# A change to a kernel

A Trainium2 kernel in raw Bass. Each change is traced through the code before it is run; then its result is given, and at the end why.

## The inputs

From the reference program:

~~~python
kernel_name = 'mk_cond_resid_d4_seqx_r4_8e9143'
~~~

The reference program's inputs, by name, type and shape:

~~~text
x: float32 [16, 256, 256]
itok_B_0_7: int32 [16]
condB_zX: float32 [16]
condB_zY: float32 [16]
condB_zR: float32 [16]
fside_BxSxS_0: float32 [16, 256, 256]
itok_B_18_1004: int32 [16]
itok_B_0_2: int32 [16]
L0_cond_weight: float32 [8, 256, 256]
L0_cond_bias: float32 [8, 256]
L2_cond_Wq: float32 [256, 256]
L2_cond_bq: float32 [256]
L2_cond_Wk: float32 [256, 256]
L2_cond_bk: float32 [256]
L2_cond_Wv: float32 [256, 256]
L2_cond_bv: float32 [256]
L2_cond_Wo: float32 [256, 256]
L2_cond_bo: float32 [256]
L2_cond_b_prev: float32 [1, 1, 256]
L2_cond_b_self: float32 [1, 1, 256]
L3_cond_wi: float32 [5, 256, 1024]
L3_cond_wo: float32 [5, 1024, 256]
L3_cond_swi: float32 [2, 256, 1024]
L3_cond_swo: float32 [2, 1024, 256]
L3_cond_g1: float32 [768, 256]
L3_cond_g2: float32 [256, 3]
~~~

## The kernel

This version passes the check below. Parts that the changes do not touch are left out, as marked.

~~~python
from contextlib import ExitStack
import numpy as np
import concourse.bass as bass
from concourse import mybir
ALU = mybir.AluOpType
ACT = mybir.ActivationFunctionType
F32 = mybir.dt.float32
F32R = mybir.dt.float32r
BF16 = mybir.dt.bfloat16
F16 = mybir.dt.float16
I32 = mybir.dt.int32
AX_X = mybir.AxisListType.X
P = 128
B = 16
S = 256
D = 256
C = D // P
H = 16
DH = D // H
SCALE = 1.0 / DH ** 0.5
HALF = H // 2
F = 1024
FC = F // P
NE = 3
CHOSEN = 2
# ... lines 26 to 35 stand in the diff
NU = len(USES)
assert NU % 2 == 0
# ... lines 38 to 49 stand in the diff
DVE_LATER = {"H2": "S1", "H3": "S5", "H4": "S9", "H5": "S13", "H6": "mT", "aT": "relu"}
AFTER = {name: rest.split() for name, rest in STEP}
FRONT = ATTENTION[FIRST_HALF:] + EARLY + ATTENTION[:FIRST_HALF]
# ... lines 53 to 57 left out
LAGS = (EARLY + ATTENTION[:FIRST_HALF] + ["x_parts", "w_parts", "s_parts", "x1_parts", "x2_parts", "react", "self"],
        ATTENTION[FIRST_HALF:] + ["half", "norm", "pvend", "att", "aT", "wo", "x3_parts"]
        + [x for stage in ATTENTION[:FIRST_HALF] for x in AFTER.get(stage, []) if x not in ("sum", "self", "store")])
# ... lines 61 to 67 stand in the diff
    for name in names:
        if not isinstance(i, int) or 0 <= i - LAG[name] < B:
            yield name, i - LAG[name]
NPROB = 3
BEHIND = 3
DVE_PARTS = [h for h in range(H) if h % 2]
# ... lines 74 to 80 stand in the diff
        return
    eng.wait_ge(sem, value)
def build(nc, x, side, seq_len, subject, label, z, w0, b0, wqkvo, vecs, wi, wo, swi, swo,
          g1, g2, consts, iota, out):
    with ExitStack() as ctx:
        def sb(name, shape, dt=F32):
            return ctx.enter_context(nc.sbuf_tensor(name, shape, dt))
        def bank(name):
            return ctx.enter_context(nc.psum_tensor(name, [P, 512], F32))
        def sem(name):
            return ctx.enter_context(nc.semaphore(name))
# ... lines 92 to 94 left out
        lin_hi = sb("lin_hi", [P, 4, C * D], F32R)
        lin_lo = sb("lin_lo", [P, 4, C * D], F32R)
        gate1 = sb("gate1", [P, NE * C, D])
# ... lines 98 to 104 stand in the diff
        len_f = sb("len_f", [B, 1])
        subject_sb = sb("subject_sb", [1, B], I32)
        label_sb = sb("label_sb", [1, B], I32)
# ... lines 108 to 111 left out
        z_sb = sb("z_sb", [P, 3])
        z_neg = sb("z_neg", [P, 1])
        z_mid = sb("z_mid", [P, 1])
        x1T = sb("x1T", [P, C, S])
        att = sb("att", [P, C, D])
        ak_hi = sb("ak_hi", [P, C, S], F32R)
        ak_lo = sb("ak_lo", [P, C, S], F32R)
        x_hi = sb("x_hi", [P, C, S], F32R)
        x_lo = sb("x_lo", [P, C, S], F32R)
        s_hi = sb("s_hi", [P, C, S], F32R)
        s_lo = sb("s_lo", [P, C, S], F32R)
        p_hi = sb("p_hi", [P, C, S], F32R)
        p_lo = sb("p_lo", [P, C, S], F32R)
        ksT = sb("ksT", [P, C, S])
        react = sb("react", [P, C, S])
        beside = sb("beside", [P, C, S])
        v_rest = beside
        q_full = sb("q_full", [P, C, S])
        x2b = sb("x2b", [P, C, S])
# ... lines 131 to 150 stand in the diff
        gate_h = sb("gate_h", [P, C, P])
        gate_s = sb("gate_s", [P, 12])
# ... lines 153 to 159 stand in the diff
        out_bank = [bank("out0"), bank("out1")]
        choice_in = sem("choice_in")
        consts_in = sem("consts_in")
        gate_in = sem("gate_in")
        lin_in = sem("lin_in")
        consts_set = sem("consts_set")
        bias_done = sem("bias_done")
        mask_set = sem("mask_set")
        rows_set = sem("rows_set")
# ... lines 169 to 174 left out
        raw_in = sem("raw_in")
        shared_in = [sem("shared_even_in"), sem("shared_odd_in")]
# ... lines 177 to 183 stand in the diff
        x1_split = sem("x1_split")
        beside_done = sem("beside_done")
# ... lines 186 to 188 left out
        q_split = sem("q_split")
# ... lines 190 to 194 left out
        q_placed = sem("q_placed")
        k_placed = sem("k_placed")
        mask_placed = sem("mask_placed")
        max_placed = sem("max_placed")
# ... lines 199 to 233 left out
        stored = sem("stored")
# ... lines 235 to 237 left out
        def front_psum(name):
            return front_bank[USE[name] % 2]
        def chunked(t):
            return t[:, :].rearrange("p (c t) -> p c t", c=C)
        def wait_filled(eng, i, name):
            wait(eng, filled, NU, i, USE[name] + 1)
        def wait_freed_dve(eng, i, name):
            wait(eng, freed_dve, len(DVE_ORDER), i, DVE_ORDER.index(name) + 1)
        def wait_freed_act(eng, i, name):
            wait(eng, freed_act, len(ACT_ORDER), i, ACT_ORDER.index(name) + 1)
# ... lines 248 to 261 left out
        def _(sp):
# ... lines 263 to 268 left out
            def load_w0(who):
                sp.dma_start(w0_raw[:, :, :], w0[bass.ds(who, 1)].rearrange("o (k p) f -> p (o k) f", p=P)).then_inc(w0_in, 16)
            def load_small(b, who):
                sp.dma_start(b0_sb[:, :], b0[bass.ds(who, 1)].rearrange("o p c -> (o p) c")).then_inc(small_in, 16)
                sp.dma_start(z_sb[:, :], z[bass.ds(b, 1)].to_broadcast([P, 3])).then_inc(small_in, 16)
            def load_wi(kind):
                sp.dma_start(raw[:, :].rearrange("p (k f) -> p k f", k=C),
                             wi[bass.ds(kind, 1)].rearrange("o (k p) f -> p (o k) f", p=P)).then_inc(raw_in, 16)
            def load_wo(kind):
                sp.dma_start(raw[:, :].rearrange("p (f d) -> p f d", d=D),
                             wo[bass.ds(kind, 1)].rearrange("o (f p) d -> p (o f) d", p=P)).then_inc(raw_in, 16)
            def load_shared(n):
                e, half, (_, at) = n // 4, n % 2, shared_piece(n)
                if n % 4 < 2:
                    sp.dma_start(raw[:, at], swi[e, half * P:(half + 1) * P]).then_inc(shared_in[half], 16)
                else:
# ... lines 285 to 328 stand in the diff
                    load_wi(kind)
                elif name == "wo_load":
                    kind = chooser(label_sb, i, wo.shape[0])
                    wait(sp, w_split, PARTS, i, SHARED + 1)
                    load_wo(kind)
                elif name == "store":
                    wait(sp, mixed, 1, i, 1)
                    sp.dma_start(out[bass.ds(i, 1)].rearrange("o (c p) t -> p (o c) t", p=P), e_out[:, CHOSEN, :, :]).then_inc(stored, 16)
# ... lines 337 to 340 left out
            load_small(0, chooser(subject_sb, 0, w0.shape[0]))
            load_s(0)
            sp.dma_start(vec[:, :, :], vecs).then_inc(consts_in, 16)
# ... lines 344 to 357 stand in the diff
            sp.wait_ge(lin_split, 4)
            load_shared(1)
            sp.dma_start(gate1[:, :, :], g1.rearrange("(k p) f -> p k f", p=P)).then_inc(gate_in, 16)
            sp.dma_start(gate2[:, :, :], g2.rearrange("(k p) f -> p k f", p=P)).then_inc(gate_in, 16)
            sp.wait_ge(choice_in, 32)
            sp.wait_ge(stored, 16)
            sp.wait_ge(rows_set, 2)
# ... lines 365 to 383 left out
        def _(pe):
# ... lines 385 to 415 left out
            def attend(i, h):
# ... lines 417 to 419 left out
                for t in range(C):
                    if h == HALF:
                        wait(pe, pv_freed, 2 * C, i, t + 1)
                    acc = pv_bank[t][:, (h % HALF) * VW:(h % HALF + 1) * VW]
                    for k in range(C):
                        at = k * S + t * P
# ... lines 426 to 429 left out
            def front(name, i):
# ... lines 431 to 442 left out
                psum = open_bank(i, name)
                if name == "x1":
                    wait(pe, in_split, 3, i, 2)
                    last = feature_major(psum, (p_hi, p_lo), x_hi, x_lo)
                elif name == "ks":
                    wait(pe, in_split, 3, i, 3)
                    last = feature_major(psum, linear(1), s_hi, s_lo)
                elif name == "q":
                    last = feature_major(psum, linear(0), s_hi, s_lo)
# ... lines 452 to 464 stand in the diff
                    wait(pe, x2_split, 1, i, 1)
                    last = feature_major(psum, linear(1), x_hi, x_lo)
                elif name == "vp":
                    last = token_major(psum, linear(2), x_hi, x_lo)
                elif name[0] == "S":
                    h = int(name[1:])
                    if h == 0:
# ... lines 472 to 481 stand in the diff
                        last = nc.tensor.transpose(psum[0:H, t * P:(t + 1) * P], s_max[:, t, :], ident[:, :])
# ... lines 483 to 493 stand in the diff
            def hidden(s, j):
                e = s // STEPS
                (hi, _), (lo, _) = expert_w(exp_hi, e), expert_w(exp_lo, e)
                if s == 0:
# ... lines 498 to 500 left out
                    pe.wait_ge(rows_set, 4)
# ... lines 502 to 506 left out
                for f in range(2):
                    at = (2 * (s % STEPS) + f) * P
# ... lines 509 to 527 left out
            def rest(name, j):
# ... lines 529 to 549 left out
            def bias_products():
                pe.wait_ge(lin_in, 64)
                pe.wait_ge(consts_in, 16 * 6)
                for c in range(C):
                    for k in range(C):
                        at = k * D + c * P
                        nc.tensor.matmul(pv_bank[0][:, c:c + 1], raw[:, at:at + P], vec[:, k, B_SELF:B_SELF + 1],
                                         start=(k == 0), stop=(k == C - 1))
                for c in range(C):
                    for k in range(C):
                        at = C * D + k * D + c * P
                        last = nc.tensor.matmul(pv_bank[0][:, 2 + 2 * c:4 + 2 * c], raw[:, at:at + P],
# ... lines 562 to 571 stand in the diff
                elif name == "vs":
                    pe.wait_ge(lin_split, 4)
# ... lines 574 to 586 left out
            for i in range(LAST, B + 2):
                for name, seq in in_turn(i):
# ... lines 589 to 610 stand in the diff
                    nc.scalar.activation(s_hi[:, :, :], s_raw[:, :, :], ACT.Copy).then_inc(in_hi, 1)
                elif name == "react":
                    wait_freed_dve(act, i, "x1")
                    nc.scalar.activation(react[:, :, :], x1T[:, :, :], ACT.Identity, bias=z_mid[:, :], scale=z_neg[:, :]
                                         ).then_inc(react_done, 1)
                elif name == "ks":
                    wait_filled(act, i, name)
                    psum = chunked(front_psum(name))
# ... lines 619 to 624 stand in the diff
                    psum = chunked(front_psum(name))
                    for c in range(C):
# ... lines 627 to 633 stand in the diff
                elif name == "x2_parts":
# ... lines 635 to 641 stand in the diff
                elif name == "vp":
                    wait_filled(act, i, name)
                    psum = chunked(front_psum(name))
# ... lines 645 to 662 left out
            def shared_hi_part(n):
                to, at = shared_piece(n)
                act.wait_ge(shared_in[n % 2], 16 * (n // 2 + 1))
                nc.scalar.activation(exp_hi[:, n // 4, to], raw[:, at], ACT.Copy).then_inc(shared_hi, 1)
            def chosen_hi_part(first, last, loaded, j):
                wait(act, raw_in, 32, j, 16 * loaded)
                at = first % (C * F)
                nc.scalar.activation(exp_hi[:, CHOSEN, first:last], raw[:, at:at + last - first], ACT.Copy).then_inc(chosen_hi, 1)
            def keep_output(e, j):
                wait(act, step_done, LSTEPS, j, (e + 1) * STEPS)
                if e == 0:
                    wait(act, stored, 16, j, 16)
                for c in range(C):
                    last = nc.scalar.activation(e_out[:, e, c, :], out_bank[c][:, 0:S], ACT.Copy)
                last.then_inc(e_out_done, 1)
# ... lines 678 to 684 stand in the diff
                    last.then_inc(att_hi_done, 1)
                elif name == "wi_part":
# ... lines 687 to 701 left out
                elif name == "x3_parts":
                    wait(act, x3_done, 1, j, 1)
                    nc.scalar.activation(x3_hi[:, :, :], x3T[:, :, :], ACT.Copy).then_inc(x3_hi_done, 1)
                elif name == "sum":
                    wait(act, gate_set, 1, j, 1)
                    for e in (0, 1):
                        n = 9 + (e + 1) % NE
                        nc.scalar.activation(e_out[:, e, :, :], e_out[:, e, :, :], ACT.Copy, scale=gate_s[:, n:n + 1]).then_inc(scaled, 1)
            def stage(name, seq):
                if name in USE or name in ("x_parts", "w_parts", "s_parts", "x1_parts", "x2_parts", "react"):
                    front(name, seq)
                else:
                    rest(name, seq)
            for i in range(FIRST):
                for name, seq in in_turn(i):
                    if seq == 0 and name == "ks":
                        act.wait_ge(consts_set, 3)
                    stage(name, seq)
                    if seq == 0 and name in SHARED_AT:
                        shared_hi_part(SHARED_AT.index(name))
# ... lines 722 to 728 left out
        def _(dve):
            link_sems = {"early": early_link, "attention": attention_link, "rest": rest_link}
            linked = dict.fromkeys(LINKS, 0)
            def link(ins, stretch, seq):
# ... lines 733 to 747 stand in the diff
                def rest_of(src, hi, lo):
                    return nc.vector.tensor_tensor(lo[:, :, :], src[:, :, :], hi[:, :, :].bitcast(F32), ALU.subtract)
                psum = chunked(front_psum(name)) if name in USE else None
                if name == "x_parts":
# ... lines 752 to 757 stand in the diff
                    for c in range(C):
                        last = nc.vector.scalar_tensor_tensor(x1T[:, c, :], psum[:, c, :], b0_sb[:, c:c + 1], x_raw[:, c, :],
                                                              ALU.add, ALU.add)
                    last.then_inc(freed_dve, 1)
                elif name == "x1_parts":
                    wait(dve, x1_hi, 1, i, 1)
                    rest_of(x1T, x_hi, x_lo).then_inc(x1_split, 1)
# ... lines 765 to 770 left out
                elif name == "lap":
                    wait_filled(dve, i, name)
                    nc.vector.scalar_tensor_tensor(react[:, :, :], psum, z_sb[:, 0:1], react[:, :, :],
                                                   ALU.mult, ALU.add).then_inc(freed_dve, 1)
                elif name == "x2_parts":
                    wait(dve, x2_hi, 1, i, 1)
                    rest_of(react, x_hi, x_lo).then_inc(x2_split, 1)
                elif name == "self":
# ... lines 779 to 785 stand in the diff
                        v = psum[:, t, :].rearrange("p (h d) -> p h d", d=DH)
                        first, second = (v_cols[:, t, :, n * DH:(n + 1) * DH] for n in range(2))
                        nc.vector.tensor_tensor(v_rest[:, t, :].rearrange("p (h d) -> p h d", d=DH), v, first, ALU.subtract)
                        last = nc.vector.tensor_tensor(second, v, first, ALU.subtract)
                    last.then_inc(freed_dve, 1)
                    for c in range(C):
                        nc.vector.tensor_scalar(x2b[:, c, :], react[:, c, :], vec[:, c, BO:BO + 1], None, ALU.add)
                elif name[0] == "S":
                    h = int(name[1:])
                    wait_filled(dve, i, name)
                    nc.vector.tensor_reduce(s_max[:, :, h:h + 1], psum, AX_X, ALU.max).then_inc(freed_dve, 1)
                    if h == H - 1:
# ... lines 798 to 800 left out
                        nc.vector.tensor_tensor(d_self[:, :, :], s_self[:, :, :], s_max[:, :, :], ALU.subtract
                                                ).then_inc(d_self_done, 1)
# ... lines 803 to 811 stand in the diff
                    if h >= NPROB:
                        wait(dve, pv_done, H, i, h - NPROB + 1)
                    linkf(nc.vector.tensor_copy(prob_hi[:, h % NPROB, :], prob[:, h % NPROB, :]))
                    nc.vector.tensor_tensor(prob_lo[:, h % NPROB, :], prob[:, h % NPROB, :], prob_hi[:, h % NPROB, :],
                                            ALU.subtract).then_inc(prob_split_dve, 1)
                if name in ("half", "att"):
                    half = 0 if name == "half" else 1
                    wait(dve, pv_done, H, i, HALF * (half + 1))
# ... lines 820 to 822 left out
                    for t in range(C):
# ... lines 824 to 826 left out
                        nc.vector.tensor_tensor(den[:, t, heads], sums[:, :, 3 * DH], p_self[:, t, heads], ALU.add).then_inc(pv_freed, 1)
# ... lines 828 to 841 left out
            def rest(name, j):
# ... lines 843 to 891 left out
                elif name == "mix":
# ... lines 893 to 895 left out
                    nc.vector.tensor_scalar(gate_s[:, 9:12], gate_s[:, 4:7], gate_s[:, 8:9], None, ALU.mult).then_inc(gate_set, 1)
# ... lines 897 to 906 left out
            def setup():
                dve.wait_ge(lin_in, 64)
                for n, w in enumerate(LIN_ORDER):
                    cols = slice(w * C * D, (w + 1) * C * D)
                    nc.vector.tensor_copy(lin_hi[:, w, :], raw[:, cols]).then_inc(lin_hi_done, 1)
                    dve.wait_ge(lin_hi_done, n + 1)
# ... lines 913 to 919 stand in the diff
                dve.wait_ge(bias_done, 1)
                nc.vector.tensor_tensor(ebias[:, 0, :], pv_bank[0][:, 0:2], vec[:, :, BQ], ALU.add)
                nc.vector.tensor_tensor(ebias[:, 1, :], pv_bank[0][:, 3:6:2], vec[:, :, BK], ALU.add)
                nc.vector.tensor_tensor(ebias[:, 2, :], pv_bank[0][:, 2:6:2], vec[:, :, BK], ALU.add).then_inc(consts_set, 1)
                dve.wait_ge(consts_set, 3)
# ... lines 925 to 931 left out
        def _(pool):
            def split_shared(n):
                to, at = shared_piece(n)
# ... lines 935 to 937 left out
            def split_chosen(first, last, n, j):
                wait(pool, chosen_hi, PARTS, j, n)
                at = first % (C * F)
                nc.gpsimd.tensor_tensor(exp_lo[:, CHOSEN, first:last], raw[:, at:at + last - first],
                                        exp_hi[:, CHOSEN, first:last].bitcast(F32), ALU.subtract).then_inc(w_split, 1)
            def stage(name, i):
                first = isinstance(i, int) and i == 0
# ... lines 945 to 949 left out
                elif name in ("x_parts", "w_parts", "s_parts"):
                    n = ("x_parts", "w_parts", "s_parts").index(name)
                    raw_part, hi, lo = ((x_raw, x_hi, x_lo), (w0_raw, p_hi, p_lo), (s_raw, s_hi, s_lo))[n]
                    wait(pool, in_hi, 3, i, n + 1)
                    nc.gpsimd.tensor_tensor(lo[:, :, :], raw_part[:, :, :], hi[:, :, :].bitcast(F32), ALU.subtract).then_inc(in_split, 1)
                elif name == "x1":
                    wait_freed_dve(pool, i, "x1")
                    nc.gpsimd.tensor_tensor(beside[:, :, 1:S - 1], x1T[:, :, 0:S - 2], x1T[:, :, 2:S], ALU.add)
# ... lines 958 to 967 stand in the diff
                    wait(pool, scaled, NE - 1, i, NE - 1)
                    wait(pool, chosen_added, 1, i, 1)
                    nc.gpsimd.tensor_tensor(y, y, e_out[:, 0, :, :], ALU.add).then_inc(mix_link, 1)
                    wait(pool, mix_link, 1, i, 1)
                    nc.gpsimd.tensor_tensor(y, y, e_out[:, 1, :, :], ALU.add).then_inc(mixed, 1)
                elif name == "vp":
                    wait_freed_dve(pool, i, "vp")
                    for t in range(C):
                        second, third = (v_cols[:, t, :, n * DH:(n + 1) * DH] for n in (1, 2))
                        last = nc.gpsimd.tensor_tensor(third, v_rest[:, t, :].rearrange("p (h d) -> p h d", d=DH), second, ALU.subtract)
                    last.then_inc(v_split, 1)
                elif name == "mT":
                    wait(pool, p_self_done, 1, i, 1)
                    own = v_self[:, :, :].rearrange("p t (h d) -> p (t h) d", d=DH)
                    nc.gpsimd.tensor_tensor(own, own, p_self[:, :, :].rearrange("p t h -> p (t h)").unsqueeze(2).to_broadcast([P, C * H, DH]),
                                            ALU.mult).then_inc(own_done, 1)
                elif name[0] == "E" and int(name[1:]) not in DVE_PARTS:
                    h = int(name[1:])
                    wait_freed_act(pool, i, name)
                    nc.gpsimd.tensor_tensor(prob_lo[:, h % NPROB, :], prob[:, h % NPROB, :], prob_hi[:, h % NPROB, :],
# ... lines 988 to 995 stand in the diff
            for i in range(FIRST):
# ... lines 997 to 1004 left out
def kernel(**inputs):
# ... lines 1006 to 1044 stand in the diff
~~~

## The check

Each version is built for the chip and then run in the instruction-level simulator with its race detector on. The run must end, and the outputs must be finite and agree with the reference within bounds. A version can fail by a data race, a semaphore race, a deadlock, NaN or inf, wrong values, a read of memory that it has not written, or a refusal by the build. The simulator fills memory that was never written with NaN and refuses most reads of bytes that still belong to an earlier tile.

## Change 1, to the kernel above

~~~diff
--- before.py
+++ after.py
@@ -26,10 +26,13 @@
 STEPS = 4
 LSTEPS = NE * STEPS
 VW = 3 * DH + 1
-ROWS_MAX = 3 * DH + 1
-ROWS_EXP = ROWS_MAX + 2
+Q_BANDS = [0, 0, 0, 1, 1, 2]
+K_BANDS = [0, 1, 2, 0, 1, 0]
+MASK_ROW = len(Q_BANDS) * DH
+ROWS_MAX = MASK_ROW + 1
+ROWS_EXP = ROWS_MAX + 3
 MASKED = -1.0e30
-EARLY = ["x1", "ks", "q", "lap", "vs"]
+EARLY = ["x1", "q", "ks", "lap", "vs"]
 ATTENTION = (["kp", "vp"] + [f"S{h}" for h in range(H)] + ["mT"] + [f"E{h}" for h in range(H)])
 USES = EARLY + ATTENTION
 USE = {name: n for n, name in enumerate(USES)}
@@ -38,12 +41,10 @@
 ACT_FREES = {"ks", "q", "vs"} | {f"E{h}" for h in range(H)}
 ACT_ORDER = [x for x in USES if x in ACT_FREES]
 DVE_ORDER = [x for x in USES if x not in ACT_FREES]
-HI_OF = {name: n + 1 for n, name in enumerate(["q", "kp"])}
-NHI = len(HI_OF)
 STEP = [("S7", "H4 x_parts"), ("S8", "w_parts"), ("S9", "P3"), ("S10", "s_parts"), ("S11", "H5 wo_part0"),
         ("S13", "P4 wo_part1"), ("S15", "H6 wo_part2"), ("mT", "P5 H7 P6 gate0 wo_part3"), ("E1", "H8"),
         ("E2", "P7"), ("E4", "H9"), ("E6", "P8"), ("E10", "half H10"), ("E12", "norm P9 gate1"), ("E14", "H11"),
-        ("E15", "P10 pvend att"), ("x1", "P11 gate2 x1_parts"), ("ks", "aT gate relu react"), ("q", "logits"),
+        ("E15", "P10 pvend att"), ("x1", "P11 gate2 x1_parts"), ("q", "aT gate relu react"), ("ks", "logits"),
         ("lap", "mix x2_parts scale wo"), ("vs", "x3_parts"), ("vp", "sum H0 self H1 P0 H2"), ("S1", "P1 wi_part"),
         ("S3", "H3 store wo_load"), ("S5", "P2")]
 FIRST_HALF = ATTENTION.index("S5") + 1
@@ -61,7 +62,7 @@
 LAG = {x: 0 if x in LAGS[0] else 1 if x in LAGS[1] else 2 for x in BODY}
 SHARED_AT = ["vs", "kp", "vp", "S1", "S4", "S7", "S10", "S13"]
 SHARED = len(SHARED_AT)
-LIN_ORDER = [1, 0, 2, 3]
+LIN_ORDER = [0, 1, 2, 3]
 PARTS = 5
 FIRST, LAST = 2, B
 def in_turn(i, names=BODY):
@@ -74,7 +75,7 @@
 N_LO_DVE = [sum(g in DVE_PARTS for g in range(h + 1)) for h in range(H)]
 N_LO_POOL = [h + 1 - N_LO_DVE[h] for h in range(H)]
 BQ, BK, BO, BV, B_PREV, B_SELF, NVEC = range(7)
-LINKS = {"early": 3, "attention": 3 + H // 2, "rest": NE * C + 2}
+LINKS = {"early": 4, "attention": 4 + H // 2, "rest": NE * C + 2}
 def wait(eng, sem, per_turn, turn, n):
     value = turn * per_turn + n
     if isinstance(value, int) and value <= 0:
@@ -98,7 +99,7 @@
         gate2 = sb("gate2", [P, C, 3])
         ident = sb("ident", [P, P])
         head_ones = sb("head_ones", [P, C * H])
-        lap_mats = sb("lap_mats", [P, 4 * P], F32R)
+        lap_mats = sb("lap_mats", [P, C * P], F32R)
         vec = sb("vec", [P, C, NVEC])
         ebias = sb("ebias", [P, 3, C])
         len_sb = sb("len_sb", [B, 1], I32)
@@ -131,20 +132,24 @@
         x3T = sb("x3T", [P, C, S])
         x3_hi = sb("x3_hi", [P, C, S], F32R)
         x3_lo = sb("x3_lo", [P, C, S], F32R)
-        q_rows = sb("q_rows", [P, HALF, S], F32R)
-        k_rows = sb("k_rows", [P, HALF, S], F32R)
+        q_rows = sb("q_rows", [P, H, S], BF16)
+        k_rows = sb("k_rows", [P, H, S], BF16)
         v_self = sb("v_self", [P, C, D])
         v_cols = sb("v_cols", [P, C, H, VW], BF16)
         s_self = sb("s_self", [P, C, H])
         s_max = sb("s_max", [P, C, H])
         d_self = sb("d_self", [P, C, H])
         p_self = sb("p_self", [P, C, H])
-        max_rows = sb("max_rows", [H, 2, S], F32R)
+        max_rows = sb("max_rows", [H, 3, S], BF16)
         mask_rows = max_rows[0:B, 0, :]
         prob = sb("prob", [P, NPROB, 2 * S])
         prob_hi = sb("prob_hi", [P, NPROB, 2 * S], F16)
         prob_lo = sb("prob_lo", [P, NPROB, 2 * S], F16)
         den = sb("den", [P, C, H])
+        q_parts = [prob_hi[:, n, :].bitcast(BF16).rearrange("p (c t) -> p c t", c=C) for n in range(3)]
+        k_parts = [prob_lo[:, n, :].bitcast(BF16).rearrange("p (c t) -> p c t", c=C) for n in range(3)]
+        q_rest, k_rest = (prob[:, n, :].rearrange("p (c t) -> p c t", c=C) for n in range(2))
+        max_rest = prob[0:H, 2, 0:S]
         hid_hi = sb("hid_hi", [P, 2, 2 * S], F32R)
         hid_lo = sb("hid_lo", [P, 2, 2 * S], F32R)
         e_out = sb("e_out", [P, NE, C, S])
@@ -153,7 +158,7 @@
         gate_terms = sb("gate_terms", [P, D])
         iota_sb = gate_terms[0:B, :]
         ones = sb("ones", [P, 1])
-        mask_dram = nc.dram_tensor("mask_scratch", (B, S), F32R, kind="Internal").ap()
+        mask_dram = nc.dram_tensor("mask_scratch", (B, S), BF16, kind="Internal").ap()
         front_bank = [bank("front0"), bank("front1")]
         pv_bank = [bank("pv0"), bank("pv1")]
         hid_bank = [bank("hid0"), bank("hid1")]
@@ -177,7 +182,10 @@
         filled = sem("filled")
         freed_act = sem("freed_act")
         freed_dve = sem("freed_dve")
-        hi_done = sem("hi_done")
+        q_part_done = sem("q_part_done")
+        q_rest_done = sem("q_rest_done")
+        k_part_done = sem("k_part_done")
+        k_rest_done = sem("k_rest_done")
         in_hi = sem("in_hi")
         in_split = sem("in_split")
         self_done = sem("self_done")
@@ -285,44 +293,44 @@
                     chunks = F // 2
                     sp.dma_start(raw[:, at].rearrange("p (f d) -> p f d", d=D),
                                  swo[e, half * chunks:(half + 1) * chunks].rearrange("(f p) d -> p f d", p=P)).then_inc(shared_in[half], 16)
-            def place(rows, part, first_row, done):
-                for e in range(2):
-                    sp.dma_start(rows[64 * e + first_row:64 * e + first_row + DH, :, :].bitcast(F32),
-                                 part[64 * e:64 * e + 64, :, :].bitcast(F32)).then_inc(done, 16)
+            def place(rows, bands, parts, n, done):
+                for band, part in enumerate(bands):
+                    if part == n:
+                        sp.dma_start(rows[band * DH:(band + 1) * DH, :, :], parts[n]).then_inc(done, 16)
             def stage(name, i):
                 if name == "x1":
                     who = chooser(subject_sb, (i + 1) % B, w0.shape[0])
                     wait_freed_dve(sp, i, "x1")
                     load_x((i + 1) % B)
-                    sp.dma_start(k_rows[3 * DH:64 + 3 * DH + 1:64, :, :].bitcast(F32),
-                                 mask_dram[bass.ds(i, 1), :].bitcast(F32).unsqueeze(1).to_broadcast([2, HALF, S])
-                                 ).then_inc(mask_placed, 16)
+                    sp.dma_start(k_rows[MASK_ROW:MASK_ROW + 1, :, :],
+                                 mask_dram[bass.ds(i, 1), :].unsqueeze(1).to_broadcast([1, H, S])).then_inc(mask_placed, 16)
                     wait(sp, in_split, 3, i, 3)
                     load_w0(who)
                     load_s((i + 1) % B)
                 elif name == "q":
-                    wait(sp, hi_done, NHI, i, HI_OF["q"])
-                    place(q_rows, p_hi, 0, q_placed)
-                    place(q_rows, p_hi, 2 * DH, q_placed)
+                    wait(sp, q_part_done, 2, i, 1)
+                    place(q_rows, Q_BANDS, q_parts, 0, q_placed)
                 elif name == "lap":
+                    wait(sp, q_part_done, 2, i, 2)
+                    place(q_rows, Q_BANDS, q_parts, 1, q_placed)
                     wait(sp, q_split, 1, i, 1)
-                    place(q_rows, p_lo, DH, q_placed)
+                    place(q_rows, Q_BANDS, q_parts, 2, q_placed)
                 elif name == "kp":
-                    wait(sp, hi_done, NHI, i, HI_OF["kp"])
-                    place(k_rows, ak_hi, 0, k_placed)
-                    place(k_rows, ak_hi, DH, k_placed)
+                    wait(sp, k_part_done, 2 * C, i, C)
+                    place(k_rows, K_BANDS, k_parts, 0, k_placed)
+                    wait(sp, k_part_done, 2 * C, i, 2 * C)
+                    place(k_rows, K_BANDS, k_parts, 1, k_placed)
                     wait_freed_dve(sp, i, "kp")
-                    place(k_rows, ak_lo, 2 * DH, k_placed)
+                    place(k_rows, K_BANDS, k_parts, 2, k_placed)
                 elif name == "self":
                     who = chooser(subject_sb, (i + 1) % B, w0.shape[0])
                     wait(sp, x2_split, 1, i, 1)
                     load_small((i + 1) % B, who)
                 elif name == "mT":
                     wait_freed_dve(sp, i, "mT")
-                    for j in range(2):
+                    for j in range(3):
                         row = ROWS_MAX + j
-                        sp.dma_start(q_rows[row:64 + row + 1:64, :, :].bitcast(F32),
-                                     max_rows[:, j, :].bitcast(F32)).then_inc(max_placed, 16)
+                        sp.dma_start(q_rows[row:row + 1, :, :], max_rows[:, j, :]).then_inc(max_placed, 16)
                 elif name == "E12":
                     kind = chooser(label_sb, i, wi.shape[0])
                     wait(sp, w_split, PARTS, i, SHARED)
@@ -344,14 +352,14 @@
             for n in LIN_ORDER:
                 sp.dma_start(raw[:, n * C * D:(n + 1) * C * D].rearrange("p (k f) -> p k f", k=C),
                              wqkvo[n].rearrange("(k p) f -> p k f", p=P)).then_inc(lin_in, 16)
-            sp.dma_start(e_out[:, 0, :, :].rearrange("p c t -> p (c t)"), consts[:, P:5 * P]).then_inc(consts_in, 16)
+            sp.dma_start(e_out[:, 0, 0, :], consts[:, P:3 * P]).then_inc(consts_in, 16)
             sp.dma_start(ident[:, :], consts[:, 0:P]).then_inc(consts_in, 16)
             sp.dma_start(iota_sb, iota).then_inc(consts_in, 16)
             sp.dma_start(len_sb[:, :], seq_len).then_inc(consts_in, 16)
-            sp.dma_start(head_ones[:, :], consts[:, 5 * P:5 * P + C * H]).then_inc(consts_in, 16)
+            sp.dma_start(head_ones[:, :], consts[:, 3 * P:3 * P + C * H]).then_inc(consts_in, 16)
             sp.dma_start(label_sb[:, :], label).then_inc(choice_in, 16)
             sp.wait_ge(mask_set, 1)
-            sp.dma_start(mask_dram.bitcast(F32), mask_rows.bitcast(F32)).then_inc(stored, 16)
+            sp.dma_start(mask_dram, mask_rows).then_inc(stored, 16)
             sp.wait_ge(bias_done, 1)
             sp.wait_ge(lin_split, 2)
             load_shared(0)
@@ -452,13 +460,9 @@
                 elif name == "lap":
                     wait(pe, x1_split, 1, i, 1)
                     for c in range(C):
-                        acc = psum[:, c * S:(c + 1) * S]
-                        own = lap_mats[:, c * P:(c + 1) * P]
-                        across = lap_mats[:, (2 + c) * P:(3 + c) * P]
-                        nc.tensor.matmul(acc, own, x_hi[:, c, :], start=True, stop=False)
-                        nc.tensor.matmul(acc, own, x_lo[:, c, :], start=False, stop=False)
-                        nc.tensor.matmul(acc, across, x_hi[:, 1 - c, :], start=False, stop=False)
-                        last = nc.tensor.matmul(acc, across, x_lo[:, 1 - c, :], start=False, stop=True)
+                        acc, beside_c = psum[:, c * S:(c + 1) * S], lap_mats[:, c * P:(c + 1) * P]
+                        nc.tensor.matmul(acc, beside_c, x_hi[:, 1 - c, :], start=True, stop=False)
+                        last = nc.tensor.matmul(acc, beside_c, x_lo[:, 1 - c, :], start=False, stop=True)
                 elif name == "vs":
                     last = token_major(psum, linear(2), s_hi, s_lo)
                 elif name == "kp":
@@ -472,10 +476,9 @@
                         wait(pe, q_placed, 16 * 6, i, 16 * 6)
                         wait(pe, k_placed, 16 * 6, i, 16 * 6)
                         wait(pe, mask_placed, 16, i, 16)
-                    at, slot = 64 * (h // HALF), h % HALF
                     for t in range(C):
-                        last = nc.tensor.matmul(psum[:, t * S:(t + 1) * S], q_rows[at:at + ROWS_MAX, slot, t * P:(t + 1) * P],
-                                                k_rows[at:at + ROWS_MAX, slot, :], start=True, stop=True)
+                        last = nc.tensor.matmul(psum[:, t * S:(t + 1) * S], q_rows[0:ROWS_MAX, h, t * P:(t + 1) * P],
+                                                k_rows[0:ROWS_MAX, h, :], start=True, stop=True)
                 elif name == "mT":
                     wait(pe, max_done, 1, i, 1)
                     for t in range(C):
@@ -483,11 +486,10 @@
                 elif name[0] == "E":
                     h = int(name[1:])
                     if h == 0:
-                        wait(pe, max_placed, 16 * 2, i, 16 * 2)
-                    at, slot = 64 * (h // HALF), h % HALF
+                        wait(pe, max_placed, 16 * 3, i, 16 * 3)
                     for k in range(C):
-                        last = nc.tensor.matmul(psum[:, k * S:(k + 1) * S], k_rows[at:at + ROWS_EXP, slot, k * P:(k + 1) * P],
-                                                q_rows[at:at + ROWS_EXP, slot, :], start=True, stop=True)
+                        last = nc.tensor.matmul(psum[:, k * S:(k + 1) * S], k_rows[0:ROWS_EXP, h, k * P:(k + 1) * P],
+                                                q_rows[0:ROWS_EXP, h, :], start=True, stop=True)
                 last.then_inc(filled, 1)
                 if name[0] == "E" and int(name[1:]) >= BEHIND:
                     attend(i, int(name[1:]) - BEHIND)
@@ -562,10 +564,10 @@
                                                 vec[:, k, B_PREV:B_PREV + 2], start=(k == 0), stop=(k == C - 1))
                 last.then_inc(bias_done, 1)
             def setup_before(name):
-                if name == "ks":
+                if name == "q":
                     bias_products()
                     pe.wait_ge(lin_split, 1)
-                elif name == "q":
+                elif name == "ks":
                     pe.wait_ge(lin_split, 2)
                 elif name == "lap":
                     pe.wait_ge(consts_set, 1)
@@ -589,22 +591,12 @@
                     stage(name, seq)
         @block.scalar
         def _(act):
-            def round_hi(i, name, dst, bias=None):
-                wait_filled(act, i, name)
-                psum = chunked(front_psum(name))
-                if bias is None:
-                    last = nc.scalar.activation(dst[:, :, :], psum, ACT.Copy)
-                else:
-                    for c in range(C):
-                        last = nc.scalar.activation(dst[:, c, :], psum[:, c, :], ACT.Identity, bias=bias[:, c:c + 1])
-                last.then_inc(hi_done, 1)
             def front(name, i):
                 if name == "x_parts":
                     wait(act, x_in, 16, i, 16)
                     nc.scalar.activation(x_hi[:, :, :], x_raw[:, :, :], ACT.Copy).then_inc(in_hi, 1)
                 elif name == "w_parts":
                     wait(act, w0_in, 16, i, 16)
-                    wait(act, q_placed, 16 * 6, i, 0)
                     nc.scalar.activation(p_hi[:, :, :], w0_raw[:, :, :], ACT.Copy).then_inc(in_hi, 1)
                 elif name == "s_parts":
                     wait(act, s_in, 16, i, 16)
@@ -619,6 +611,8 @@
                     for c in range(C):
                         last = nc.scalar.activation(ksT[:, c, :], psum[:, c, :], ACT.Identity, bias=ebias[:, 1, c:c + 1])
                     last.then_inc(freed_act, 1)
+                    wait(act, q_rest_done, 1, i, 1)
+                    nc.scalar.activation(q_parts[1], q_rest, ACT.Copy).then_inc(q_part_done, 1)
                 elif name == "q":
                     wait_filled(act, i, name)
                     wait(act, qk_done, 1, i - 1, 1)
@@ -627,7 +621,7 @@
                         last = nc.scalar.activation(q_full[:, c, :], psum[:, c, :], ACT.Identity, bias=ebias[:, 0, c:c + 1])
                     last.then_inc(freed_act, 1)
                     wait_freed_act(act, i, name)
-                    nc.scalar.activation(p_hi[:, :, :], q_full[:, :, :], ACT.Copy).then_inc(hi_done, 1)
+                    nc.scalar.activation(q_parts[0], q_full[:, :, :], ACT.Copy).then_inc(q_part_done, 1)
                 elif name == "x1_parts":
                     wait_freed_dve(act, i, "x1")
                     nc.scalar.activation(x_hi[:, :, :], x1T[:, :, :], ACT.Copy).then_inc(x1_hi, 1)
@@ -635,7 +629,14 @@
                     wait_freed_dve(act, i, "lap")
                     nc.scalar.activation(x_hi[:, :, :], react[:, :, :], ACT.Copy).then_inc(x2_hi, 1)
                 elif name == "kp":
-                    round_hi(i, name, ak_hi, ebias[:, 2, :])
+                    wait_filled(act, i, name)
+                    psum = chunked(front_psum(name))
+                    for c in range(C):
+                        nc.scalar.activation(k_parts[0][:, c, :], psum[:, c, :], ACT.Identity, bias=ebias[:, 2, c:c + 1]
+                                             ).then_inc(k_part_done, 1)
+                    for c in range(C):
+                        wait(act, k_rest_done, C, i, c + 1)
+                        nc.scalar.activation(k_parts[1][:, c, :], k_rest[:, c, :], ACT.Copy).then_inc(k_part_done, 1)
                 elif name == "vs":
                     wait_filled(act, i, name)
                     nc.scalar.activation(v_self[:, :, :], chunked(front_psum(name)), ACT.Copy).then_inc(freed_act, 1)
@@ -678,7 +679,6 @@
             def rest(name, j):
                 if name == "aT":
                     wait(act, att_turned, 1, j, 1)
-                    wait(act, k_placed, 16 * 6, j, 16 * 6)
                     psum = chunked(pv_bank[0])
                     for c in range(C):
                         last = nc.scalar.activation(ak_hi[:, c, :], psum[:, c, :], ACT.Identity, bias=vec[:, c, BV:BV + 1])
@@ -733,15 +733,6 @@
                 linked[stretch] += 1
                 ins.then_inc(link_sems[stretch], 1)
                 wait(dve, link_sems[stretch], LINKS[stretch], seq, linked[stretch])
-            def lo_part(i, name, hi, lo, bias=None):
-                wait(dve, hi_done, NHI, i, HI_OF[name])
-                psum = chunked(front_psum(name))
-                if bias is None:
-                    return nc.vector.tensor_tensor(lo[:, :, :], psum, hi[:, :, :].bitcast(F32), ALU.subtract)
-                for c in range(C):
-                    last = nc.vector.scalar_tensor_tensor(lo[:, c, :], psum[:, c, :], bias[:, c:c + 1],
-                                                          hi[:, c, :].bitcast(F32), ALU.add, ALU.subtract)
-                return last
             def front(name, i):
                 def linkf(ins):
                     link(ins, "early" if name in EARLY + ["x_parts", "react"] else "attention", i)
@@ -752,6 +743,7 @@
                     wait(dve, small_in, 32, i, 32)
                     nc.vector.tensor_scalar(z_neg[:, :], z_sb[:, 2:3], -1.0, None, ALU.mult)
                     linkf(nc.vector.scalar_tensor_tensor(z_mid[:, :], z_sb[:, 1:2], -2.0, z_sb[:, 2:3], ALU.mult, ALU.add))
+                    linkf(nc.vector.scalar_tensor_tensor(z_mid[:, :], z_sb[:, 0:1], -2.0, z_mid[:, :], ALU.mult, ALU.add))
                     nc.vector.tensor_scalar(z_mid[:, :], z_mid[:, :], 1.0, None, ALU.add)
                 elif name == "x1":
                     wait_filled(dve, i, name)
@@ -779,7 +771,14 @@
                     wait(dve, self_done, 1, i, 1)
                     nc.vector.tensor_copy(s_self[:, :, :], pv_bank[0][:, 0:C * H].rearrange("p (t h) -> p t h", h=H))
                 elif name == "kp":
-                    lo_part(i, name, ak_hi, ak_lo, ebias[:, 2, :]).then_inc(freed_dve, 1)
+                    for c in range(C):
+                        wait(dve, k_part_done, 2 * C, i, c + 1)
+                        nc.vector.scalar_tensor_tensor(k_rest[:, c, :], psum[:, c, :], ebias[:, 2, c:c + 1], k_parts[0][:, c, :],
+                                                              ALU.add, ALU.subtract).then_inc(k_rest_done, 1)
+                    for c in range(C):
+                        wait(dve, k_part_done, 2 * C, i, C + c + 1)
+                        last = nc.vector.tensor_tensor(k_parts[2][:, c, :], k_rest[:, c, :], k_parts[1][:, c, :], ALU.subtract)
+                    last.then_inc(freed_dve, 1)
                 elif name == "vp":
                     wait(dve, v_hi, 1, i, 1)
                     for t in range(C):
@@ -803,9 +802,11 @@
                 elif name == "mT":
                     wait_filled(dve, i, name)
                     rows = front_psum(name)[0:H, 0:S]
-                    linkf(nc.vector.tensor_scalar(max_rows[:, 0, :], rows, -1.0, None, ALU.mult))
-                    nc.vector.scalar_tensor_tensor(max_rows[:, 1, :], rows, -1.0, max_rows[:, 0, :].bitcast(F32),
-                                                   ALU.mult, ALU.subtract).then_inc(freed_dve, 1)
+                    first, second, third = (max_rows[:, n, :] for n in range(3))
+                    linkf(nc.vector.tensor_scalar(first, rows, -1.0, None, ALU.mult))
+                    nc.vector.scalar_tensor_tensor(max_rest, rows, -1.0, first, ALU.mult, ALU.subtract)
+                    linkf(nc.vector.scalar_tensor_tensor(second, rows, -1.0, first, ALU.mult, ALU.subtract))
+                    nc.vector.tensor_tensor(third, max_rest, second, ALU.subtract).then_inc(freed_dve, 1)
                 if name[0] == "E" and int(name[1:]) in DVE_PARTS:
                     h = int(name[1:])
                     wait_freed_act(dve, i, name)
@@ -913,7 +914,7 @@
                     nc.vector.tensor_tensor(lin_lo[:, w, :], raw[:, cols], lin_hi[:, w, :].bitcast(F32), ALU.subtract
                                             ).then_inc(lin_split, 1)
                 dve.wait_ge(consts_in, 16 * 6)
-                nc.vector.tensor_copy(lap_mats[:, :], e_out[:, 0, :, :].rearrange("p c t -> p (c t)")).then_inc(consts_set, 1)
+                nc.vector.tensor_copy(lap_mats[:, :], e_out[:, 0, 0, :]).then_inc(consts_set, 1)
                 nc.vector.tensor_copy(len_f[:, :], len_sb[:, :]).then_inc(consts_set, 1)
                 dve.wait_ge(consts_set, 2)
                 nc.vector.tensor_scalar(mask_rows, iota_sb, len_f[:, :], MASKED, ALU.is_ge, ALU.mult).then_inc(mask_set, 1)
@@ -958,10 +959,13 @@
                     ends = x1T[:, :, 1:S - 1:S - 3]
                     nc.gpsimd.tensor_tensor(beside[:, :, 0:S:S - 1], ends, ends, ALU.add).then_inc(beside_done, 1)
                 elif name == "q":
-                    wait(pool, hi_done, NHI, i, HI_OF["q"])
-                    nc.gpsimd.tensor_tensor(p_lo[:, :, :], q_full[:, :, :], p_hi[:, :, :].bitcast(F32), ALU.subtract).then_inc(q_split, 1)
+                    wait(pool, q_part_done, 2, i, 1)
+                    nc.gpsimd.tensor_tensor(q_rest, q_full[:, :, :], q_parts[0], ALU.subtract).then_inc(q_rest_done, 1)
+                elif name == "ks":
+                    wait(pool, q_part_done, 2, i, 2)
+                    nc.gpsimd.tensor_tensor(q_parts[2], q_rest, q_parts[1], ALU.subtract).then_inc(q_split, 1)
                 elif name == "vs":
-                    wait_freed_act(pool, i, "q")
+                    wait_freed_act(pool, i, "ks")
                     nc.gpsimd.tensor_tensor(ksT[:, :, :], ksT[:, :, :], q_full[:, :, :], ALU.mult).then_inc(qk_done, 1)
                 elif name == "sum":
                     y = e_out[:, CHOSEN, :, :]
@@ -988,8 +992,8 @@
                                             ALU.subtract).then_inc(prob_split_pool, 1)
                 if first and name in SHARED_AT:
                     split_shared(SHARED_AT.index(name))
-            nc.gpsimd.memset(q_rows[:, :, :].bitcast(F32), 1.0).then_inc(rows_set, 1)
-            nc.gpsimd.memset(k_rows[:, :, :].bitcast(F32), 1.0).then_inc(rows_set, 1)
+            nc.gpsimd.memset(q_rows[:, :, :], 1.0).then_inc(rows_set, 1)
+            nc.gpsimd.memset(k_rows[:, :, :], 1.0).then_inc(rows_set, 1)
             nc.gpsimd.memset(v_cols[:, :, :, :], 1.0).then_inc(rows_set, 1)
             nc.gpsimd.memset(ones[:, :], 1.0).then_inc(rows_set, 1)
             pool.wait_ge(rows_set, 4)
@@ -1006,39 +1010,41 @@
     import concourse.bacc as bacc
     from concourse.bass_utils import run_bass_kernel_spmd as run
     a = {k: np.ascontiguousarray(v) for k, v in inputs.items()}
-    order = [8 * c + 4 * e + n for e in range(2) for n in range(4) for c in range(2)]
-    v_perm = np.array([h * DH + d for h in order for d in range(DH)])
-    qk_perm = np.array([P * c + 64 * e + DH * n + d for c in range(2) for e in range(2) for d in range(DH) for n in range(4)])
-    wqkvo = np.stack([a["L2_cond_Wq"][:, qk_perm], a["L2_cond_Wk"][:, qk_perm], a["L2_cond_Wv"][:, v_perm],
-                      a["L2_cond_Wo"][v_perm, :]])
+    feat = np.array([C * p + c for c in range(C) for p in range(P)])
+    qk_perm = np.array([(C * n + c) * DH + d for c in range(C) for d in range(DH) for n in range(HALF)])
+    wqkvo = np.stack([a["L2_cond_Wq"][feat][:, qk_perm], a["L2_cond_Wk"][feat][:, qk_perm], a["L2_cond_Wv"][feat],
+                      a["L2_cond_Wo"][:, feat]])
     def by_partition(v):
         return v.reshape(C, P).T
-    vecs = np.stack([by_partition(v) for v in (a["L2_cond_bq"][qk_perm], a["L2_cond_bk"][qk_perm], a["L2_cond_bo"], a["L2_cond_bv"][v_perm],
-                                               a["L2_cond_b_prev"].reshape(D), a["L2_cond_b_self"].reshape(D))], axis=2)
-    lap = np.zeros((D, D), np.float32)
-    for m in range(D):
-        lap[m, m] = -2.0
-        for k in (m - 1, m + 1):
-            lap[k if 0 <= k < D else 2 * m - k, m] += 1.0
+    vecs = np.stack([by_partition(v) for v in (a["L2_cond_bq"][qk_perm], a["L2_cond_bk"][qk_perm], a["L2_cond_bo"][feat],
+                                               a["L2_cond_bv"], a["L2_cond_b_prev"].reshape(D)[feat],
+                                               a["L2_cond_b_self"].reshape(D)[feat])], axis=2)
+    lap = np.zeros((C, P, P), np.float32)
+    for m in range(P):
+        for c in range(C):
+            for k in (C * m + c - 1, C * m + c + 1):
+                k = k if 0 <= k < D else 2 * (C * m + c) - k
+                lap[c, k // C, m] += 1.0
     ones = np.zeros((P, C, H), np.float32)
     for c in range(C):
         for m in range(P):
-            ones[m, c, (m // 64) * HALF + 2 * (m % 4) + c] = 1.0
-    consts = np.concatenate([np.eye(P, dtype=np.float32), lap[0:P, 0:P], lap[P:, P:], lap[P:, 0:P], lap[0:P, P:],
-                             ones.reshape(P, C * H)], axis=1)
+            ones[m, c, C * (m % HALF) + c] = 1.0
+    consts = np.concatenate([np.eye(P, dtype=np.float32), lap[0], lap[1], ones.reshape(P, C * H)], axis=1)
     iota = np.tile(np.arange(S, dtype=np.float32), (B, 1))
+    g1 = a["L3_cond_g1"].reshape(NE, D, D)[:, feat].reshape(NE * D, D)
+    back = np.argsort(feat)
     arrays = {
-        "x": a["x"].transpose(0, 2, 1), "side": a["fside_BxSxS_0"].transpose(0, 2, 1), "seq_len": a["itok_B_18_1004"].reshape(B, 1),
+        "x": a["x"].transpose(0, 2, 1)[:, feat], "side": a["fside_BxSxS_0"].transpose(0, 2, 1)[:, feat], "seq_len": a["itok_B_18_1004"].reshape(B, 1),
         "subject": a["itok_B_0_7"].reshape(1, B), "label": a["itok_B_0_2"].reshape(1, B),
         "z": np.stack([a["condB_zX"], a["condB_zY"], a["condB_zR"]], axis=1),
-        "w0": a["L0_cond_weight"].transpose(0, 2, 1), "b0": a["L0_cond_bias"].reshape(-1, C, P).transpose(0, 2, 1),
+        "w0": a["L0_cond_weight"].transpose(0, 2, 1)[:, feat][:, :, feat], "b0": a["L0_cond_bias"][:, feat].reshape(-1, C, P).transpose(0, 2, 1),
         "wqkvo": wqkvo, "vecs": vecs,
-        "wi": a["L3_cond_wi"], "wo": a["L3_cond_wo"], "swi": a["L3_cond_swi"], "swo": a["L3_cond_swo"],
-        "g1": a["L3_cond_g1"], "g2": a["L3_cond_g2"], "consts": consts, "iota": iota,
+        "wi": a["L3_cond_wi"][:, feat], "wo": a["L3_cond_wo"][:, :, feat], "swi": a["L3_cond_swi"][:, feat],
+        "swo": a["L3_cond_swo"][:, :, feat], "g1": g1, "g2": a["L3_cond_g2"], "consts": consts, "iota": iota,
     }
     arrays = {f"in_{k}": np.ascontiguousarray(v) for k, v in arrays.items()}
     nc = bacc.Bacc("TRN2", target_bir_lowering=False, num_devices=1, dynamic_dma_scratch_size=1024)
     args = [nc.dram_tensor(k, v.shape, mybir.dt.from_np(v.dtype), kind="ExternalInput").ap() for k, v in arrays.items()]
     out = nc.dram_tensor("out", (B, D, S), F32, kind="ExternalOutput").ap()
     build(nc, *args, out)
-    return np.ascontiguousarray(run(nc, [arrays], core_ids=[0]).results[0]["out"].transpose(0, 2, 1))
+    return np.ascontiguousarray(run(nc, [arrays], core_ids=[0]).results[0]["out"][:, back].transpose(0, 2, 1))
~~~

### Trace

1. Hunks in order.
 - Constants: `MASK_ROW` = 96, `ROWS_MAX` = 97, `ROWS_EXP` = 100. `EARLY` puts q before ks, and `STEP` and `LIN_ORDER` follow. `LINKS` early and attention each gain 1.
 - SBUF: `lap_mats` is 256 wide. `q_rows`, `k_rows` and `max_rows` become BF16. `q_parts`, `k_parts`, `q_rest`, `k_rest` and `max_rest` alias `prob_hi`, `prob_lo` and `prob`.
 - Semaphores: `hi_done` gives way to `q_part_done`, `q_rest_done`, `k_part_done`, `k_rest_done`.
 - SP: `place`, the mask row, three max rows, new constant columns.
 - PE: lap with two products per chunk, S and E on `[0:97]` and `[0:100]`, setup waits.
 - ACT: q, ks and kp rewritten; the `q_placed` wait in w_parts and the `k_placed` wait in aT removed.
 - DVE: z_mid, kp, mT, the lap copy.
 - Pool: q, ks, vs, memsets.
 - Host: feature order 2p+c, permutations, output order.

2. Space. `q_rows` was 8·256·4 = 8192 bytes per partition and is now 16·256·2 = 8192; `k_rows` likewise. `max_rows` falls from 2048 to 1536 and `lap_mats` from 2048 to 1024. The new names are views, so nothing grows.

3. Placement. The source `[128, 2, 256]` and destination `[16, 16, 256]` both hold 65536 elements. In flat order, source row (p, c) lands at d = p//8, h = 2(p%8)+c. `qk_perm` puts head 2n+c, dim d at c·128 + 8d + n, so p = 8d+n gives the same d and h. `head_ones` uses `C * (m % HALF) + c`, which agrees. Bands 0,0,0,1,1,2 issue 3+2+1 DMAs per operand, so `16 * 6` is exact.

4. Matmul rows. S contracts 97 rows: q row 96 stays 1.0 and k row 96 is the mask. E adds q rows 97 to 99, the three parts of minus the maximum, against k rows left at 1.0. `max_placed` gets three DMAs and is waited for at `16 * 3`. Two BF16 operands on the PE match in type.

5. Do the aliases of `prob*` collide with heads 13 to 15 of the previous sequence? `pvend` stands in the E15 step, before q, and PE matmuls complete in program order. `wait_filled` for q on ACT therefore follows those reads; Pool follows through `q_part_done`, and DVE at kp through `k_part_done`. In the other direction, E0 follows S0, where PE waits for all 96 counts of `q_placed` and `k_placed`; the third parts are placed only after `q_split` and `freed_dve` of kp. ACT's E writes are behind those DMAs. `max_rest` in slot 2 is consumed before mT's `freed_dve`, hence before `max_placed` and E2. The aliases are ordered.

6. Removed waits. `p_hi` no longer feeds q_rows. w_parts of i+1 waits `w0_in`, whose DMA is issued after SP's `wait_freed_dve(sp, i, "x1")`, so the x1 products that read `p_hi` are done. `ak_hi` no longer feeds k_rows; aT waits `att_turned`, which PE raises after its earlier products. Both removals close.

7. Counts. early gains one `linkf` (z_mid), 3 to 4. mT has two instead of one, so attention is 4 + 8. `q_part_done` gets 1 in q and 1 in ks per turn; `k_part_done` gets 2 + 2 = 2·C. Turn 1 in kp waits at 5, 6, 7, 8. All increments of each come from one engine.

8. Deadlock? ACT ks needs `q_rest_done`, which Pool q gives after ACT q. ACT kp needs `k_rest_done`, given by DVE once after each of ACT's first two increments. No cycle appears in the printed lines.

9. mT on DVE: `third` reads `max_rest` and `second`. The link is on `second`, the later instruction of the same FIFO engine, so its wait covers `max_rest` as well.

10. Laplacian. Neighbours of feature 2m+c lie in chunk 1−c at row k//2, which is what `x_hi[:, 1 - c, :]` meets. The edges reflect: −1 becomes 1, 256 becomes 254. The dropped −2 diagonal returns as `z_sb[:, 0:1], -2.0` in z_mid. Host permutations on w0, wi, wo, swi, swo, g1 and `back` are consistent. `LIN_ORDER` 0,1 matches lin_split 1 for q and 2 for ks.

11. kp's PSUM bank. `psum = chunked(front_psum(name))` is one `[P, 512]` fp32 tensor: 2048 bytes per partition, one bank, with chunk 0 in bytes 0–1023 and chunk 1 in 1024–2047. ACT runs `k_parts[0][:, c, :], psum[:, c, :]` with `.then_inc(k_part_done, 1)` on each c. DVE's first wait is `k_part_done, 2 * C, i, c + 1`, so on turn 0 it passes at 1. DVE then reads `psum[:, 0, :]`, and ACT's next instruction reads `psum[:, 1, :]`.
 Does anything order these two? ACT waits for `k_rest_done` only after both of its PSUM reads. DVE waits for the second ACT read only before its own c = 1. Nothing does, on any turn from 0 to 15.

12. Are two reads harmless? The Trainium skill's page "PSUM — Partial Sum Buffer" says a ScalarE read and a VectorE read of one bank and quadrant at once collide even on disjoint columns, with wrong reader data. Both instructions cover all 128 partitions, so all four quadrants match. The overlap is also the likely schedule, since ACT goes straight on while DVE is released. The removed code incremented `hi_done` only on `last`, after both chunks, which kept the engines apart.

13. Other banks: q and ks are read by ACT alone, and q's remainder comes from `q_full` in SBUF. lap and mT are read by DVE alone. vp's DVE part waits `v_hi`; its ACT lines are left out.

14. Weighing: layout, counts, aliases and arithmetic hold. The one fault is the unordered ACT and DVE reads of kp's bank, met at sequence 0. The forecast is a reported PSUM bank conflict; the remaining doubt is whether the detector flags a pair of reads.

Verdict before the run: it fails with a data race (chance of passing: 36 in 100).

### Result

The version failed with a data race.

~~~text
RaceCondition: Single-core race (core 0)
READ(s_lo) without proper synchronization with prior op WRITE(s_lo) which is Pool instruction #12, but this READ is only synchronized with Pool instructions through #11.
Prior Instruction I-4233 :  PL TensorTensor wait:S[in_hi]>=3 out=[dt.float32r@s_lo_set:[[512, 128], [1, 512]]] in=[dt.float32@s_raw_set:[[512, 128], [1, 512]], dt.float32@s_hi_set:[[512, 128], [1, 512]]] op=AluOpType.subtract  update:S[in_split]++1
Current Instruction I-490 :  PE Matmult out=[dt.float32@front1_set:[[512, 128], [1, 256]]] in=[dt.float32r@s_lo_set:[[512, 128], [1, 256]], dt.float32r@lin_hi_set:[[2048, 128], [1, 128]]] start_tensor_calc=False stop_tensor_calc=False tile_size=(128, 128) tile_position=(0, 0) 
~~~

## Trying a fix

The message pairs Pool #12 (I-4233), which subtracts `s_hi` from `s_raw` into `s_lo` and increments `in_split`, with PE I-490, which reads `s_lo` against `lin_hi` while ordered only through Pool #11. `x1` waits for two counts; `s_lo` is the third. `EARLY = ["x1", "q", "ks", "lap", "vs"]` moved q ahead, but the wait for count 3 stayed in ks. It belongs at q and then covers ks. The same slip stands on ACT: q reads `ebias[:, 0, ...]`, while `consts_set` 3 is awaited only at ks; that test moves to q too. `bias_products` already precedes q on PE. The separate read collision of steps 11 and 12 is closed by making DVE wait for both of ACT's kp bank reads, `C` counts.

~~~diff
--- before.py
+++ after.py
@@ -454,7 +454,7 @@
                     last = feature_major(psum, (p_hi, p_lo), x_hi, x_lo)
                 elif name == "ks":
-                    wait(pe, in_split, 3, i, 3)
                     last = feature_major(psum, linear(1), s_hi, s_lo)
                 elif name == "q":
+                    wait(pe, in_split, 3, i, 3)
                     last = feature_major(psum, linear(0), s_hi, s_lo)
                 elif name == "lap":
@@ -715,5 +715,5 @@
             for i in range(FIRST):
                 for name, seq in in_turn(i):
-                    if seq == 0 and name == "ks":
+                    if seq == 0 and name == "q":
                         act.wait_ge(consts_set, 3)
                     stage(name, seq)
@@ -773,5 +773,5 @@
                 elif name == "kp":
                     for c in range(C):
-                        wait(dve, k_part_done, 2 * C, i, c + 1)
+                        wait(dve, k_part_done, 2 * C, i, C)
                         nc.vector.scalar_tensor_tensor(k_rest[:, c, :], psum[:, c, :], ebias[:, 2, c:c + 1], k_parts[0][:, c, :],
                                                               ALU.add, ALU.subtract).then_inc(k_rest_done, 1)
~~~

PE reaches q before ks, so its wait for three counts orders both readers after the write of `s_lo`. ACT reads `ebias` only after all three constants are set, and nothing printed before that needs ACT's q. In kp, ACT gives both first counts before waiting for `k_rest_done`, so no cycle arises. Totals and space stay the same. The remaining risk is a hidden fault in the aliases of `prob` or in left-out lines that still assume ks first. Chance of passing: 77 in 100.

The patched version passed the check.

The pass confirms that the reported race is gone; the patched version was not run on a chip. It cures the fault, but no run tested the ACT or DVE hunk alone. The DVE wait gives up the overlap of its chunk 0 with ACT's chunk 1 read, and could stand once before the loop. The forecast's "both readers" is short by one: vs reads `s_lo` too, also behind q's wait.

## Why change 1 failed

The deciding rule comes from the code and the message: a read must be ordered after another engine's compute write that it reads, where no explicit drain or barrier stands between them by a wait for the count of that write or of a later compute instruction of that engine, or by a chain of waits that leads back to it, and a wait standing later in the reader's queue does not help. Here the printed lines give q no other chain to Pool's write of `s_lo`, and the message shows it ordered only through Pool #11. Before the change, ks came first on PE, and its wait covered q and vs through program order. The same rule holds for ACT and `ebias`.

A chip would be exposed too: its engines run in parallel and synchronize only through semaphores, so q could read a stale or partly written `s_lo`.

The trace in hindsight. The forecast of a data race was right by a wrong cause: steps 11, 12 and 14 blame kp's PSUM bank, while the message names `s_lo`.
Step 14 is false: "The one fault is the unordered ACT and DVE reads".
Step 10 checked the `lin_split` waits after the reorder but not `in_split`, and no step checked ACT's `consts_set` wait, although its lines are printed in the kernel.
The kp suspicion is not refuted. The patched version lacks that overlap, and no run shows whether the detector flags two reads. By the PSUM page it would harm a chip.

To carry over. When a change swaps the order of two stages on an engine, list the waits in and before the stage that used to come first, and check that each still precedes the first read it guards; here `in_split` at 3 on PE and `consts_set` at 3 on ACT had to move from ks to q.
